# A change to a kernel

A Trainium2 kernel in raw Bass. Each change is traced through the code before it is run; then its result is given, and at the end why.

## The inputs

From the reference program:

~~~python
kernel_name = 'mk_conv_attn_hybrid_d2_conv_nchw128_r4_519542'
~~~

The reference program's inputs, by name, type and shape:

~~~text
x: float32 [8, 32, 16, 16]
L0_conv_offset_w: float32 [18, 32, 3, 3]
L0_conv_offset_b: float32 [18]
L0_conv_weight: float32 [32, 32, 3, 3]
L0_conv_bias: float32 [32]
L1_attn_W_in: float32 [32, 128]
L1_attn_W_delta: float32 [64, 64]
L1_attn_W_B: float32 [64, 64]
L1_attn_W_C: float32 [64, 64]
L1_attn_W_out: float32 [64, 32]
L1_attn_A: float32 [64, 64]
L1_attn_D: float32 [64]
L1_ffn_ffn_w1: float32 [33, 19, 32, 128]
L1_ffn_ffn_b1: float32 [33, 19, 128]
L1_ffn_ffn_w2: float32 [33, 19, 128, 32]
L1_ffn_ffn_b2: float32 [33, 19, 32]
L1_ffn_wq: float32 [33, 19, 32, 32]
L1_ffn_wk: float32 [33, 19, 32, 32]
L1_ffn_wv: float32 [33, 19, 32, 32]
L1_ffn_wo: float32 [33, 19, 32, 32]
L1_ffn_attn_mask: bool [33, 19]
L1_ffn_ffn_mask: bool [33, 19]
~~~

## The kernel

This version passes the check below. Parts that the changes do not touch are left out, as marked.

~~~python
from contextlib import ExitStack
import concourse.bass as bass
from concourse import mybir
B, C, HW = 8, 32, 256
SIDE = 16
PAIRS, HALVES = 4, 2
TAPS = 9
OFFS = 2 * TAPS
DI = 64
LAYERS, OPS, HID = 33, 19, 128
TOK = HALVES * HW
SEQ = PAIRS * HW
GN_EPS = 1e-5
BANK = 512
GROUPS, PER = 4, 16
BATCH, BATCHES = 14, 4
LAST = BATCH * BATCHES
CHUNKS, PLACES, STEP = 4, 16, 8
def columns(sizes):
    at, out = 0, {}
    for name, size in sizes:
        out[name] = (at, at + size)
        at += size
    return out, at
CONST, CONST_W = columns([("offset_b", 1), ("conv_b", 1), ("level", SIDE), ("ident", 128),
                          ("centre", 128), ("pairs", PAIRS), ("onehot", HALVES * (2 * PER - 1)), ("grid", TOK)])
SSM, SSM_W = columns([("w_xs", PAIRS * DI), ("w_delta", 128), ("w_b", 128), ("w_c", 128),
                      ("w_gate", PAIRS * HALVES * 128), ("w_out", HALVES * C), ("a", DI)])
def hybrid_kernel(nc, x, const, offset_w, conv_w, ssm_w, spread_w, masks, steps, w_attn, w_up, w_down, out):
    f32, bf16, i32, u32, u8 = (mybir.dt.float32, mybir.dt.bfloat16, mybir.dt.int32, mybir.dt.uint32, mybir.dt.uint8)
    ALU = mybir.AluOpType
    ACT = mybir.ActivationFunctionType
    AX = mybir.AxisListType
    SCALE = 1.0 / C ** 0.5
    ctx = ExitStack()
    with ctx:
        def sb(name, shape, dt=f32):
            return ctx.enter_context(nc.sbuf_tensor(name, shape, dt))
        def sem(name):
            return ctx.enter_context(nc.semaphore(name))
# ... lines 41 to 44 left out
        zero_bf = sb("zero_bf", [128, BANK], bf16)
        chosen = sb("chosen", [128, 3 * PER - 1])
        part = {n: cst[:, a:b] for n, (a, b) in CONST.items()}
        ident = part["ident"]
# ... lines 49 to 65 left out
        POOL = 45312
        pool = sb("pool", [128, POOL])
        used = {"conv": 0, "ssm": 0, "ffn": 0}
        def region(phase, n):
            a = used[phase]
            used[phase] = a + n
            assert used[phase] <= POOL
            return pool[:, a:a + n]
        PADDED = SIDE + 2
        HATS = 8 * 6 * SIDE
# ... lines 76 to 91 left out
        RING = 2 * BATCH
# ... lines 93 to 96 left out
        crossed = region("ssm", 2 * SEQ)
# ... lines 98 to 129 left out
        ps = ctx.enter_context(nc.psum_tensor("ps", [128, 8 * BANK], f32))
        def bank(i, n=1):
            return ps[:, i * BANK:(i + n) * BANK]
        SLOTS = 3
        def on_pool(e):
            return 2 <= e < DI - 4
        def on_dve_upto(e):
            return sum(not on_pool(i) for i in range(e + 1))
        def on_pool_upto(e):
            return sum(on_pool(i) for i in range(e + 1))
        def cross_upto(b, i):
            if b < BATCHES - 1:
                return min(32 * CHUNKS, 32 * CHUNKS * (i + 1) // 9)
            return (18, 36, 56, 78, 102, 128)[i]
        def chunks_done(b, i):
            before = cross_upto(b, i - 1) if i else 0
            return [k for k in range(CHUNKS) if before < 32 * (k + 1) <= cross_upto(b, i)]
        def place_in_batch(e):
            b, i = divmod(e - BATCH - 2, BATCH)
            if b >= BATCHES - 1:
                return BATCHES - 1, e - BATCH * BATCHES - 2
            return b, i
        def slot(e):
            return bank(2 + 2 * ((e + 2) % SLOTS), 2)
# ... lines 154 to 168 left out
        delta_done, xs_done, b_done, gate_in_done, c_done = map(
            sem, ["delta_done", "xs_done", "b_done", "gate_in_done", "c_done"])
        xs_ready, gate_ready, row0_picks_ready = sem("xs_ready"), sem("gate_ready"), sem("row0_picks_ready")
        part_rest, bx_ready, c_ready = map(sem, ["part_rest", "bx_ready", "c_ready"])
        part_ready = [sem(f"part_ready{p}") for p in range(3)]
        stack_in = [sem(f"stack_in{g}") for g in range(GROUPS)]
        delta_copied, pool_dbx_ready = sem("delta_copied"), sem("pool_dbx_ready")
        delta_spread, da_ready, dbx_ready, scanned, prod_ready, y_done = map(
            sem, ["delta_spread", "da_ready", "dbx_ready", "scanned", "prod_ready", "y_done"])
        cross_zeroed, c_placed_ready, cross_done, cross_copied, pick_done, batch_gated = map(
            sem, ["cross_zeroed", "c_placed_ready", "cross_done", "cross_copied", "pick_done", "batch_gated"])
        late_gate_in, late_gate_ready = sem("late_gate_in"), sem("late_gate_ready")
        places_ready, rows_done, rows_ready, blocks_ready, weights_ready = map(
            sem, ["places_ready", "rows_done", "rows_ready", "blocks_ready", "weights_ready"])
        gated_ready, mix_done, last_prod_ready, table_input = map(
            sem, ["gated_ready", "mix_done", "last_prod_ready", "table_input"])
# ... lines 185 to 200 left out
        ROWS = 3
        def sampling_chunk(dve, it, j):
            dve.wait_ge(hat_ready, it + 1)
            if it:
                dve.wait_ge(samp_turned, 6 * (it - 1) + 2 * j + 2)
            now = hat[:, it, :, 2 * j:2 * j + 2, :]
            dve.tensor_tensor(samp[j].rearrange("p c (y x) -> p c y x", y=SIDE),
                              now[:, :, 0, :].unsqueeze(3).broadcast_to([128, 8, SIDE, SIDE]),
                              now[:, :, 1, :].unsqueeze(2).broadcast_to([128, 8, SIDE, SIDE]),
                              ALU.mult).then_inc(samp_made[j], 1)
        def column_half(c):
            return slice(c * BANK, (c + 1) * BANK)
        def turn_bank(q):
            return 4 if q == PAIRS - 1 else 2
        def hold(eng, semaphore, value):
            eng.wait_ge(semaphore, value)
            eng.sem_inc(held, 1)
        def load_control(eng, regs):
            eng.load(regs, ctl[0:1, 0:4])
            eng.sem_inc(ctl_read, 1)
        def store(eng, half):
            eng.dma_start(out[half], fin[:, half * HW:(half + 1) * HW]).then_inc(out_stored, 16)
        def control_registers(eng, tag):
            return [eng.alloc_register(f"{tag}_{n}") for n in ("layer", "op", "attn", "ffn")]
        def counters(eng, tag):
            regs = [eng.alloc_register(f"{tag}_{n}") for n in ("steps", "attns", "ffns")]
            for r in regs:
                eng.reg_mov(r, 0)
            return regs
        @block.sync
        def _(sp):
# ... lines 232 to 240 left out
            for p, groups in ((0, (0, 1)), (1, (0, 1)), (2, (0, 1)), (0, (2,)), (1, (2,)), (2, (2,)),
                              (0, (3,)), (1, (3,)), (2, (3,))):
                sp.wait_ge(part_ready[p], 2)
                for g in groups:
                    sp.dma_start(stack[32 * p:32 * p + 32, g * SEQ:(g + 1) * SEQ],
                                 pieces[p][32 * g:32 * g + 32, :]).then_inc(stack_in[g], 16)
            regs = control_registers(sp, "sp")
# ... lines 248 to 251 left out
            with sp.While(lambda: sp.snap(layer) < LAYERS):
                with sp.If(sp.snap(steps_done) > 0):
                    hold(sp, step_over, sp.snap(steps_done))
                sp.reg_add(steps_done, steps_done, 1)
                at = sp.snap(sp.snap(layer) * OPS + sp.snap(op), min_val=0, max_val=LAYERS * OPS - 1)
                sp.dma_start(wup, w_up[bass.ds(at, 1), :, :].rearrange("o c n -> (o c) n").unsqueeze(0)
                             .broadcast_to([PAIRS, C, HID + 1])).then_inc(w_up_in, 16)
                sp.dma_start(wdn, w_down[bass.ds(at, 1), :, :].rearrange("o c n -> (o c) n")).then_inc(w_down_in, 16)
                hold(sp, w_up_in, sp.snap(steps_done) * 16)
                hold(sp, w_down_in, sp.snap(steps_done) * 16)
# ... lines 262 to 267 left out
        def _(pool_e):
            pool_e.memset(ones[:, :], 1.0).then_inc(table_input, 1)
            pool_e.memset(eps[:, :], GN_EPS).then_inc(eps_set, 1)
            pool_e.memset(zero_bf[:, :], 0.0).then_inc(zero_set, 1)
            pool_e.memset(xpad, 0.0).then_inc(pad_zeroed, 1)
            pool_e.wait_ge(spread_in, 16)
# ... lines 274 to 280 left out
            pool_e.tensor_copy(row0_picks[:, :].rearrange("p (k d) -> p k d", k=GROUPS * HALVES),
                               ident.rearrange("p (k j) -> p k j", j=PER)[:, :, 0].unsqueeze(2)
                               .broadcast_to([128, GROUPS * HALVES, DI])).then_inc(row0_picks_ready, 1)
            pool_e.memset(by_place[:, DI:], 0.0).then_inc(places_ready, 1)
            pool_e.tensor_copy(by_place[:, 0:DI].rearrange("p (j g) -> p j g", g=GROUPS),
                               ident.rearrange("p (g b j) -> p b j g", g=GROUPS, b=HALVES)[:, 0]).then_inc(places_ready, 1)
            pool_e.memset(w_gate_late[:, :], 0.0).then_inc(weights_ready, 1)
            pool_e.wait_ge(places_ready, 2)
            for b in range(BATCHES + 1):
                pool_e.tensor_copy(by_row[:, b * 128:(b + 1) * 128].rearrange("p (m k) -> p m k", k=PLACES),
                                   by_place[:, b * BATCH:b * BATCH + PLACES].unsqueeze(1)
                                   .broadcast_to([128, 8, PLACES])).then_inc(places_ready, 1)
            pool_e.wait_ge(ssmw_in, 16)
            pool_e.tensor_copy(a_cols[:, :], wt["a"]).then_inc(weights_ready, 1)
            by_pair = wt["w_gate"].rearrange("p (q a g b j) -> p q a b g j", q=PAIRS, a=HALVES, g=GROUPS, b=HALVES)
            pool_e.tensor_copy(gate_cols.rearrange("p (q j g) -> p q g j", q=PAIRS, g=GROUPS),
                               by_pair[:, :, 0, 0]).then_inc(weights_ready, 1)
            pool_e.wait_ge(weights_ready, 3)
            by_e = gate_cols.rearrange("p (q e) -> p q e", q=PAIRS)
            for b in range(BATCHES):
                at = b * PAIRS * PLACES
                pool_e.tensor_copy(w_gate[:, at:at + PAIRS * PLACES].rearrange("p (q i) -> p q i", q=PAIRS),
                                   by_e[:, :, b * BATCH:b * BATCH + PLACES]).then_inc(weights_ready, 1)
            for half in range(HALVES):
                to = w_gate_late[:, half * 128:(half + 1) * 128].rearrange("p (q b n) -> p q b n", q=PAIRS, b=HALVES)
                pool_e.tensor_copy(to[:, :, half, 0:DI - LAST].rearrange("p q (j g) -> p q g j", g=GROUPS),
                                   by_pair[:, :, half, half, :, LAST // GROUPS:]).then_inc(weights_ready, 1)
            pool_e.wait_ge(ln_out, 1)
            pool_e.memset(c_placed, 0.0).then_inc(cross_zeroed, 1)
            pool_e.memset(crossed, 0.0).then_inc(cross_zeroed, 1)
            pool_e.wait_ge(rows_ready, 1)
            pool_e.wait_ge(blocks_ready, 1)
            pool_e.tensor_tensor(w_mix[:, :].rearrange("p (b m c) -> p b m c", b=BATCHES, c=C),
                                 out_rows[:, 0:BATCHES * C].rearrange("p (b c) -> p b c", c=C).unsqueeze(2)
                                 .broadcast_to([128, BATCHES, 8, C]),
                                 blocks[:, :].unsqueeze(1).unsqueeze(3).broadcast_to([128, BATCHES, 8, C]),
                                 ALU.mult).then_inc(weights_ready, 1)
            pool_e.tensor_tensor(w_mix_late[:, :].rearrange("p (a q c) -> p q a c", a=HALVES, q=PAIRS),
                                 out_rows[:, BATCHES * C:].unsqueeze(1).unsqueeze(1)
                                 .broadcast_to([128, PAIRS, HALVES, C]),
                                 blocks[:, :].rearrange("p (q a) -> p q a", a=HALVES).unsqueeze(3)
                                 .broadcast_to([128, PAIRS, HALVES, C]), ALU.mult).then_inc(weights_ready, 1)
            pool_e.wait_ge(c_ready, 1)
            pool_e.wait_ge(cross_zeroed, 2)
            for half in range(HALVES):
                rows = slice(DI * half, DI * half + DI)
                if half:
                    pool_e.wait_ge(c_placed_ready, 2)
                for r in range(2):
                    pool_e.tensor_copy(
                        c_placed[rows, :].rearrange("p (b r u i) -> p b r u i", r=2, u=4, i=STEP)[:, :, r, 2 * half + r, :],
                        cn[rows, :].rearrange("p (b r i) -> p b r i", r=2, i=STEP)[:, :, r, :]).then_inc(c_placed_ready, 1)
            pool_e.wait_ge(c_placed_ready, 4)
            pool_e.wait_ge(bx_ready, 1)
            for e in range(DI):
                if on_pool(e):
                    n = on_pool_upto(e) - 1
                    pool_e.wait_ge(delta_copied, n + 1)
                    if e >= 3:
                        pool_e.wait_ge(scanned, e - 2)
                    pool_e.tensor_tensor(dbx[e % 3], bx, delta_wide[n % 2], ALU.mult).then_inc(pool_dbx_ready, 1)
            for e in range(LAST, DI - 2):
                pool_e.wait_ge(scanned, e + 1)
                of = state[e % RING]
                pool_e.tensor_tensor(of, of, cn, ALU.mult).then_inc(prod_ready, 1)
            pool_e.wait_ge(scanned, DI - 1)
            of = state[(DI - 2) % RING]
            for c in range(2):
                pool_e.tensor_tensor(of[:, column_half(c)], of[:, column_half(c)], cn[:, column_half(c)],
                                     ALU.mult).then_inc(late_prod_ready, 1)
            pool_e.wait_ge(mix_done, 1)
            pool_e.memset(wbd, 0.0).then_inc(wbd_zeroed, 1)
        @block.scalar
        def _(act):
            def bring_in(function, n):
                act.activation(unused[:, 0:1], ones[:, :], function).then_inc(act_step, 1)
                act.wait_ge(act_step, n)
            act.wait_ge(table_input, 1)
            bring_in(ACT.Sqrt, 1)
            act.wait_ge(eps_set, 1)
            act.wait_ge(gn_var, 2)
            act.activation(gsd[:, :], mv[:, :, 1], ACT.Sqrt, bias=eps[:, :]).then_inc(gn_sd, 1)
            def evacuate_filters(n):
                half, side = divmod(n, 2)
                for two in range(2):
                    act.wait_ge(z_done, 2 * n + two + 1)
                    act.activation(zs[:, half, 2 * two:2 * two + 2, side, :], bank(3 + 2 * two, 2)
                                   .rearrange("p (q k) -> p q k", q=2)[:, :, 0:TAPS * C], ACT.Copy).then_inc(z_ready, 1)
            def hats(i):
                act.wait_ge(hat_abs, i + 1)
                v = hat[:, i, :, :, :].rearrange("p c o y -> p (c o y)")
                act.activation(v, v, ACT.Relu, bias=1.0, scale=-1.0).then_inc(hat_ready, 1)
            evacuate_filters(0)
            evacuate_filters(1)
            hats(0)
            evacuate_filters(2)
            evacuate_filters(3)
            act.wait_ge(rows_done, 1)
            act.activation(out_rows[:, :], bank(0)[:, 0:(BATCHES + 1) * C], ACT.Copy).then_inc(rows_ready, 1)
            hats(1)
            for it in range(HALVES * ROWS):
                for j in range(3):
                    if it:
                        act.wait_ge(chunk_summed, 3 * (it - 1) + j + 1)
                    for side in range(2):
                        s = 2 * j + side
                        act.wait_ge(samp_turned, 6 * it + s + 1)
                        act.activation(sampT[j][:, 2 * side:2 * side + 2].rearrange("p q h n -> p (q h n)"),
                                       bank(2 + 2 * (s % 3), 2), ACT.Copy).then_inc(turned_ready, 1)
                    if j == 0 and 0 < it < HALVES * ROWS - 1:
                        hats(it + 1)
            def layer_norm(n):
                act.wait_ge(ln_cen, n + 1)
                act.activation(sq[:, :], bank(1), ACT.Square).then_inc(ln_sq, 1)
                act.wait_ge(ln_var, n + 1)
                act.activation(root[:, :], bank(2)[:, 0:16], ACT.Sqrt, bias=eps[:, :]).then_inc(ln_sd, 1)
            layer_norm(0)
            bring_in(ACT.Silu, 2)
            act.wait_ge(xs_done, 1)
            act.activation(xs, bank(4, 2), ACT.Copy).then_inc(xs_ready, 1)
            act.wait_ge(gate_in_done, 1)
            act.activation(gate, bank(6, 2), ACT.Silu).then_inc(gate_ready, 1)
            for c in range(2):
                act.wait_ge(delta_done, c + 1)
                act.activation(pieces[0][:, column_half(c)], bank(2 + c), ACT.Copy).then_inc(part_ready[0], 1)
            for c in range(2):
                act.wait_ge(part_rest, c + 1)
                act.activation(pieces[1][:, column_half(c)], rest[:, column_half(c)], ACT.Copy)\
                   .then_inc(part_ready[1], 1)
            bring_in(ACT.Exp, 3)
            act.wait_ge(c_done, 2)
            act.activation(cn, bank(4, 2), ACT.Copy).then_inc(c_ready, 1)
            def copy_cross(b, k):
                pair, side = divmod(k, 2)
                act.wait_ge(cross_done, CHUNKS * b + k + 1)
                if b:
                    act.wait_ge(pick_done, 2 * (b - 1) + pair + 1)
                to = crossed[:, pair * SEQ:(pair + 1) * SEQ].rearrange("p (i s q c) -> p s q c i", i=STEP, s=2, q=PAIRS)
                act.activation(to[:, side, :, 0:BATCH, :],
                               bank((k + 1) % 2)[:, 0:PAIRS * BATCH * STEP].rearrange("p (q c i) -> p q c i", q=PAIRS, i=STEP),
                               ACT.Copy).then_inc(cross_copied, 1)
            act.wait_ge(cross_zeroed, 2)
            act.wait_ge(weights_ready, 2)
            for e in range(DI):
                j, g = divmod(e, GROUPS)
                act.wait_ge(delta_spread, e + 1)
                if on_pool(e):
                    n = on_pool_upto(e) - 1
                    if n >= 2:
                        act.wait_ge(pool_dbx_ready, n - 1)
                    act.activation(delta_wide[n % 2], slot(e), ACT.Copy).then_inc(delta_copied, 1)
                    act.wait_ge(delta_copied, n + 1)
                else:
                    act.wait_ge(dbx_ready, on_dve_upto(e))
                decay = slot(e).rearrange("p (q n) -> p q n", q=PAIRS)
                act.activation(decay[:, :, 1:HW], decay[:, :, 1:HW], ACT.Exp,
                               scale=a_cols[:, PER * g + j:PER * g + j + 1]).then_inc(da_ready, 1)
                act.activation(decay[:, :, 0], zero_bf[:, 0:PAIRS], ACT.Copy).then_inc(da_ready, 1)
                if e >= BATCH + 2:
                    b, i = place_in_batch(e)
                    for k in chunks_done(b, i):
                        copy_cross(b, k)
            act.wait_ge(late_gate_in, 1)
            act.activation(gate_late, bank(2)[:, 0:HW], ACT.Silu).then_inc(late_gate_ready, 1)
            bring_in(ACT.Sqrt, 4)
            layer_norm(1)
            regs = control_registers(act, "act")
            steps_done, attns, ffns = counters(act, "act")
            act.wait_ge(ctl_ready, 1)
            load_control(act, regs)
            with act.While(lambda: act.snap(regs[0]) < LAYERS):
                act.reg_add(steps_done, steps_done, 1)
                with act.If(act.snap(regs[2]) > 0):
                    a = act.snap(attns)
                    at = act.snap(act.snap(regs[0]) * OPS + act.snap(regs[1]), min_val=0, max_val=LAYERS * OPS - 1)
                    act.dma_start(wat, w_attn[bass.ds(at, 1), :, :].rearrange("o c n -> (o c) n").unsqueeze(0)
                                  .broadcast_to([PAIRS, C, 128])).then_inc(w_attn_in, 16)
                    act.activation(unused[:, 1:2], ones[:, :], ACT.Exp).then_inc(exp_table, 1)
                    act.wait_ge(exp_table, a + 1)
                    act.wait_ge(qkv_done, 3 * a + 1)
                    act.activation(qs, bank(0), ACT.Copy).then_inc(qv_ready, 1)
                    act.wait_ge(qkv_done, 3 * a + 3)
                    act.activation(vs, bank(2), ACT.Copy).then_inc(qv_ready, 1)
                    for q in range(PAIRS):
                        act.wait_ge(max_ready, PAIRS * a + q + 1)
                        if q >= 2:
                            act.wait_ge(probT_done, PAIRS * a + q - 1)
                        for c in range(4):
                            i = 4 * q + c
                            act.activation(es[q % 2][:, c, :], bank(4 + 2 * (q % 2), 2)[:, c * HW:(c + 1) * HW],
                                           ACT.Exp, bias=nm[:, i:i + 1], scale=SCALE,
                                           accum_out=sm[:, i:i + 1]).then_inc(exp_done, 1)
                    act.wait_ge(ri_turn_done, a + 1)
                    act.activation(ri_turned, bank(1), ACT.Copy).then_inc(ri_turned_ready, 1)
                    act.reg_add(attns, attns, 1)
                with act.If(act.snap(regs[3]) > 0):
                    f = act.snap(ffns)
                    act.activation(unused[:, 2:3], ones[:, :], ACT.Relu).then_inc(relu_table, 1)
# ... lines 479 to 493 left out
        def _(dve):
            made = [0]
            def step(ins):
                ins.then_inc(dve_step, 1)
                made[0] += 1
            def settle():
                dve.wait_ge(dve_step, made[0])
# ... lines 501 to 519 left out
            dve.wait_ge(const_in, 16)
            dve.tensor_reduce(blocks[:, :], ident.rearrange("p (m k) -> p m k", k=PLACES), AX.X, ALU.add)\
               .then_inc(blocks_ready, 1)
            dve.wait_ge(off_done, 1)
            dve.scalar_tensor_tensor(off, bank(2), part["offset_b"], part["grid"], ALU.add, ALU.add)\
               .then_inc(off_ready, 1)
            def distances(i):
                kk, half = divmod(i, HALVES)
                pos = bank(1)[:, half * HW:(half + 1) * HW].rearrange("p (c o) -> p c o", c=8)[:, :, 6 * kk:6 * kk + 6]
                v = hat[:, i, :, :, :]
                dve.tensor_tensor(v, pos.unsqueeze(3).broadcast_to([128, 8, 6, SIDE]),
                                  part["level"].unsqueeze(1).unsqueeze(1).broadcast_to([128, 8, 6, SIDE]),
                                  ALU.subtract).then_inc(hat_diff, 1)
                dve.wait_ge(hat_diff, i + 1)
                flat = v.rearrange("p c o y -> p (c o y)")
                dve.scalar_tensor_tensor(flat, flat, -1.0, flat, ALU.mult, ALU.max).then_inc(hat_abs, 1)
# ... lines 536 to 544 left out
            def layer_norm(n, dst):
                dve.wait_ge(ln_sq, n + 1)
                step(dve.tensor_copy(cen[:, :], bank(1)))
                dve.wait_ge(ln_sd, n + 1)
                step(dve.reciprocal(inv[:, :], root[:, :]))
                settle()
                dve.tensor_copy(inv_wide[:, :].rearrange("p (k c) -> p k c", k=16),
                                inv[:, :].unsqueeze(2).broadcast_to([128, 16, C])).then_inc(ln_inv, 1)
                dve.wait_ge(ln_turned, n + 1)
                return dve.tensor_tensor(dst[:, :], cen[:, :], bank(2), ALU.mult)
# ... lines 555 to 577 left out
            def added(e):
                dve.wait_ge(delta_spread, e + 1)
                if e >= 3:
                    dve.wait_ge(scanned, e - 2)
                dve.tensor_tensor(dbx[e % 3], bx, slot(e), ALU.mult).then_inc(dbx_ready, 1)
            def may_scan(e):
                if on_pool(e):
                    dve.wait_ge(pool_dbx_ready, on_pool_upto(e))
                else:
                    dve.wait_ge(dbx_ready, on_dve_upto(e))
                dve.wait_ge(da_ready, 2 * e + 2)
                if e >= RING:
                    dve.wait_ge(cross_done, CHUNKS * ((e - RING) // BATCH + 1))
            def gate_batch(b):
                dve.wait_ge(gate_ready, 1)
                dve.wait_ge(pick_done, 2 * b + 2)
                mine = gate[:, 2 * 128 * b:2 * 128 * (b + 1)]
                dve.tensor_tensor(mine, bank(0)[:, 0:2 * 128], mine, ALU.mult).then_inc(batch_gated, 1)
            added(0)
            for e in range(DI - 1):
# ... lines 598 to 600 left out
                dve.tensor_tensor_scan(state[e % RING], slot(e), dbx[e % 3], 0.0, ALU.mult, ALU.add)\
                   .then_inc(scanned, 1)
                if e >= 2 * BATCH and e % BATCH == 0:
                    gate_batch(e // BATCH - 2)
            may_scan(DI - 1)
            last = state[(DI - 1) % RING]
            for c in range(2):
# ... lines 608 to 611 left out
                dve.tensor_tensor(last[:, column_half(c)], last[:, column_half(c)], cn[:, column_half(c)],
                                  ALU.mult).then_inc(last_prod_ready, 1)
            gate_batch(BATCHES - 1)
            dve.wait_ge(late_gate_ready, 1)
            dve.wait_ge(y_done, 1)
# ... lines 617 to 650 left out
            def publish(n):
                dve.tensor_copy(ctl[:, 1:2], idx[:, 0:1]).then_inc(ctl_words, 1)
                dve.wait_ge(ctl_step, 6 * n + 5)
                dve.tensor_copy(ctl[:, 0:1], cur[:, :]).then_inc(ctl_words, 1)
                dve.wait_ge(ctl_words, 2 * n + 2)
                dve.wait_ge(ctl_step, 6 * n + 6)
                dve.sem_inc(ctl_ready, 1)
                dve.load(regs, ctl[0:1, 0:4])
# ... lines 659 to 674 left out
                    def attention_step(ins):
                        ins.then_inc(attn_step, 1)
                        chain[0] += 1
                        dve.wait_ge(attn_step, 5 * a + chain[0])
                    def maxima(q):
                        dve.wait_ge(score_done, PAIRS * a + q + 1)
                        m = slice(4 * q, 4 * q + 4)
                        attention_step(dve.tensor_reduce(mx[:, m], bank(4 + 2 * (q % 2), 2)
                                                         .rearrange("p (c k) -> p c k", c=4), AX.X, ALU.max))
                        dve.tensor_scalar(nm[:, m], mx[:, m], -SCALE, None, ALU.mult).then_inc(max_ready, 1)
                    def turned(q):
                        dve.wait_ge(probT_done, PAIRS * a + q + 1)
                        dve.tensor_copy(pt[q % 2], bank(turn_bank(q), 2)).then_inc(probT_ready, 1)
# ... lines 688 to 720 left out
        def _(pe):
            def quad(q):
                return slice(C * q, C * q + C)
            def offset_taps(taps):
                for t in taps:
                    dy, dx = divmod(t, 3)
                    ins = pe.matmul(bank(2), offw[:, t * 128:(t + 1) * 128], xpad[:, :, dy:dy + SIDE, dx:dx + SIDE],
                                    start=t == 0, stop=t == TAPS - 1)
                return ins
            def filters(n):
                half, side = divmod(n, 2)
                for q in range(PAIRS):
                    if n == 2 and q == 0:
# ... lines 734 to 736 left out
                    if n and q % 2 == 0:
                        pe.wait_ge(z_ready, 2 * n - 1 + q // 2)
                    px = xn[quad(q), half * HW + side * 128:half * HW + side * 128 + 128]
                    ins = pe.matmul(bank(3 + q)[:, 0:TAPS * C], px, convw[quad(q), :], start=True, stop=True)
                    if q % 2:
                        ins.then_inc(z_done, 1)
            def turn_out_rows():
                pe.wait_ge(ssmw_in, 16)
                pe.wait_ge(places_ready, 2 + BATCHES + 1)
                for b in range(BATCHES + 1):
                    ins = pe.matmul(bank(0)[:, b * C:(b + 1) * C],
                                    by_row[:, b * 128:(b + 1) * 128], wt["w_out"][:, 0:C], start=True, stop=True)
                ins.then_inc(rows_done, 1)
            def keep_warm(n, at=7):
                for _ in range(n):
                    pe.matmul(bank(at), zero_bf[:, 0:128], zero_bf[:, :], start=True, stop=True)
            pe.wait_ge(zero_set, 1)
            keep_warm(20)
# ... lines 755 to 762 left out
            for c in range(4):
                ins = pe.transpose(bank(1)[:, c * 128:(c + 1) * 128], off[:, c * 128:(c + 1) * 128], ident)
            ins.then_inc(offT_done, 1)
            for n in range(1, 4):
                filters(n)
            pe.wait_ge(z_ready, 8)
            def turn(it, j):
                pe.wait_ge(samp_made[j], it + 1)
                for side in range(2):
                    s = 2 * j + side
                    if 6 * it + s >= 3:
                        pe.wait_ge(turned_ready, 6 * it + s - 2)
                    for q in range(2):
                        for hh in range(2):
                            for t in range(2):
                                at = q * BANK + hh * HW + t * 128
                                ins = pe.transpose(bank(2 + 2 * (s % 3), 2)[:, at:at + 128],
                                                   samp[j][:, 4 * t + 2 * side + q, hh * 128:hh * 128 + 128], ident)
                    ins.then_inc(samp_turned, 1)
            def tap_sum(it, j):
                kk, half = divmod(it, HALVES)
                k = 3 * kk + j
                pe.wait_ge(turned_ready, 6 * it + 2 * j + 2)
                for hh in range(2):
                    for q in range(PAIRS):
                        ins = pe.matmul(bank(0)[quad(q), half * HW:(half + 1) * HW],
                                        zs[:, half, q, hh, k * C:(k + 1) * C],
                                        sampT[j][:, q, hh, :], start=False, stop=False)
                ins.then_inc(chunk_summed, 1)
            chunks = [(it, j) for it in range(HALVES * ROWS) for j in range(3)]
            for n, chunk in enumerate(chunks):
                turn(*chunk)
                if n == 0:
                    pe.wait_ge(x_in, 16 * HALVES)
                    pe.wait_ge(rows_ready, 1)
                    pe.matmul(bank(0), ident, xq[:, :], start=True, stop=False)
                if n:
                    tap_sum(*chunks[n - 1])
            tap_sum(*chunks[-1])
            pe.matmul(bank(0), zero_bf[:, 0:128], zero_bf[:, :], start=False, stop=True).then_inc(conv_done, 1)
            def layer_norm(n, src):
                pe.wait_ge(ln_in, n + 1)
                pe.matmul(bank(1), part["centre"], src[:, :], start=True, stop=True).then_inc(ln_cen, 1)
                keep_warm(4)
                pe.wait_ge(ln_sq, n + 1)
                for c in range(4):
                    ins = pe.matmul(bank(2)[:, PAIRS * c:PAIRS * (c + 1)], sq[:, c * 128:(c + 1) * 128], part["pairs"],
                                    start=True, stop=True)
                ins.then_inc(ln_var, 1)
                keep_warm(4)
                pe.wait_ge(ln_inv, n + 1)
                for c in range(4):
                    ins = pe.transpose(bank(2)[:, c * 128:(c + 1) * 128], inv_wide[:, c * 128:(c + 1) * 128], ident)
                ins.then_inc(ln_turned, 1)
            layer_norm(0, t1)
            def project(at, weights, inc):
                for c in range(2):
                    pe.matmul(bank(at + c), weights, xs[:, column_half(c)], start=True, stop=True).then_inc(inc, 1)
            pe.wait_ge(weights_ready, 3 + BATCHES)
            pe.wait_ge(ln_out, 1)
            for q in range(PAIRS):
                for half in range(HALVES):
                    ins = pe.matmul(bank(4, 2)[DI * half:DI * half + DI, q * HW:(q + 1) * HW],
                                    wt["w_xs"][:, q * DI:(q + 1) * DI], tn[:, half * HW:(half + 1) * HW],
                                    start=True, stop=True)
            ins.then_inc(xs_done, 1)
            tokens = tn[:, :].rearrange("p (h s w r) -> p s w h r", h=HALVES, s=2, w=8)
            for b in range(BATCHES):
                for s in range(2):
                    ins = pe.matmul(bank(6 + b // 2)[DI * s:DI * s + DI, (b % 2) * HW:(b % 2 + 1) * HW],
                                    w_gate[:, b * DI:(b + 1) * DI], tokens[:, s], start=True, stop=True)
            ins.then_inc(gate_in_done, 1)
            pe.wait_ge(xs_ready, 1)
# ... lines 836 to 840 left out
            def spread_row0(g):
                for p in range(3):
                    for c in range(2):
                        if g == 0:
                            pe.wait_ge(part_ready[p], c + 1)
                        ins = pe.matmul(slot(g)[:, column_half(c)], row0_picks[:, g * 128:(g + 1) * 128],
                                        pieces[p][:, column_half(c)], start=p == 0, stop=p == 2)
                ins.then_inc(delta_spread, 1)
            def spread_delta(e):
                j, g = divmod(e, GROUPS)
                if e == 0:
                    pe.wait_ge(gate_ready, 1)
                if e == 1:
                    pe.wait_ge(part_rest, 2)
                if e == 2:
                    pe.wait_ge(c_ready, 1)
                if e >= SLOTS:
                    pe.wait_ge(scanned, e - SLOTS + 1)
                if j == 0:
                    spread_row0(g)
                    return
                if j == 1:
                    pe.wait_ge(stack_in[g], 16 * 3)
                for c in range(2):
                    ins = pe.matmul(slot(e)[:, column_half(c)], picks[:, j * 128:(j + 1) * 128],
                                    stack[0:96, g * SEQ + c * BANK:g * SEQ + (c + 1) * BANK], start=True, stop=True)
                ins.then_inc(delta_spread, 1)
            in_ring = states.rearrange("p (e q t) -> p e q t", e=RING, q=PAIRS)
            def cross(b, at):
                k, rest_at = divmod(at, 32)
                pair, side = divmod(k, 2)
                q, rest_at = divmod(rest_at, 8)
                r, c = divmod(rest_at, 4)
                if rest_at == 0 and q == 0:
                    if k == 1 and b:
                        pe.wait_ge(batch_gated, b)
                    if CHUNKS * b + k >= 2:
                        pe.wait_ge(cross_copied, CHUNKS * b + k - 1)
                t0 = side * 128 + (pair * 4 + c) * 16 + r * STEP
                first = (b % 2) * BATCH
                col = (q * HW + t0) // STEP * 32
                ins = pe.matmul(bank((k + 1) % 2)[quad(c), q * BATCH * STEP:(q + 1) * BATCH * STEP],
                                c_placed[:, col:col + 32], in_ring[:, first:first + BATCH, q, t0:t0 + STEP],
                                start=r == 0, stop=r == 1)
                if at % 32 == 31:
                    ins.then_inc(cross_done, 1)
            def pick(b, pair, places):
                pe.wait_ge(cross_copied, CHUNKS * b + CHUNKS)
                for i in places:
                    at = (pair * STEP + i) * 128
                    ins = pe.matmul(bank(0)[:, pair * 128:(pair + 1) * 128].rearrange("p (x i) -> p x i", i=STEP)[:, :, i],
                                    crossed[:, at:at + 128], ident.rearrange("p (x i) -> p x i", i=STEP)[:, :, i],
                                    start=True, stop=True)
                if i == STEP - 1:
                    ins.then_inc(pick_done, 1)
            def add_late(e, q):
                n = e - LAST
                return pe.matmul(bank(3)[quad(q), 0:HW], chosen[:, PER - 1 - n:3 * PER - 1 - n],
                                 state[e % RING][:, q * HW:(q + 1) * HW], start=False, stop=e == DI - 1)
            mix = bank(1).rearrange("p (h s w r) -> p s w h r", h=HALVES, s=2, w=8)
            def mix_batch(b):
                pe.wait_ge(batch_gated, b + 1)
                for s in range(2):
                    at = (2 * b + s) * 128
                    pe.matmul(mix[:, s], w_mix[:, at:at + 128], gate[:, b * HW:(b + 1) * HW],
                              start=False, stop=False)
            for e in range(DI):
                spread_delta(e)
                if e == BATCH + 2:
                    pe.wait_ge(c_placed_ready, 4)
                if e >= BATCH + 2:
                    b, i = place_in_batch(e)
                    done = cross_upto(b, i - 1) if i else 0
                    if i == 0:
                        pe.wait_ge(scanned, BATCH * (b + 1))
                    for at in range(done, cross_upto(b, i)):
                        cross(b, at)
                    if b < BATCHES - 1 and i >= 10:
                        pair, two = divmod(i - 10, 2)
                        pick(b, pair, range(STEP // 2 * two, STEP // 2 * (two + 1)))
            pe.wait_ge(scanned, DI - 2)
            pe.wait_ge(weights_ready, 7 + BATCHES)
            for half in range(HALVES):
                ins = pe.matmul(bank(2)[:, 0:HW], w_gate_late[:, half * 128:(half + 1) * 128],
                                tn[:, half * HW:(half + 1) * HW], start=half == 0, stop=half == 1)
            ins.then_inc(late_gate_in, 1)
            pe.wait_ge(chosen_ready, 2)
            pe.matmul(bank(3)[:, 0:HW], zero_bf[:, 0:128], zero_bf[:, 0:HW], start=True, stop=False)
            for e in range(LAST, DI - 2):
                if e == DI - 4:
                    for pair in range(2):
                        pick(BATCHES - 1, pair, range(STEP))
                    pe.matmul(bank(1), zero_bf[:, 0:128], zero_bf[:, :], start=True, stop=False)
                    for b in range(BATCHES - 1):
                        mix_batch(b)
                pe.wait_ge(prod_ready, e - LAST + 1)
                for q in range(PAIRS):
                    add_late(e, q)
            for c in range(2):
                pe.wait_ge(late_prod_ready, c + 1)
                pe.wait_ge(last_prod_ready, c + 1)
                for e in (DI - 2, DI - 1):
                    for q in (2 * c, 2 * c + 1):
                        ins = add_late(e, q)
            ins.then_inc(y_done, 1)
            mix_batch(BATCHES - 1)
            pe.wait_ge(gated_ready, 1)
            for half in range(HALVES):
                ins = pe.matmul(bank(1)[:, half * HW:(half + 1) * HW], w_mix_late[:, half * 128:(half + 1) * 128],
                                gate_late, start=False, stop=half == 1)
            ins.then_inc(mix_done, 1)
            layer_norm(1, t2)
            regs = control_registers(pe, "pe")
            steps_done, attns, ffns = counters(pe, "pe")
            def first_token(n):
                pe.wait_ge(h_ready, n)
                pe.matmul(bank(3)[0:1, 0:32], h[:, 0:1], ident[:, 0:C], start=True, stop=True).then_inc(row_done, 1)
            first_token(1)
            keep_warm(14)
            pe.wait_ge(ctl_ready, 1)
            load_control(pe, regs)
            with pe.While(lambda: pe.snap(regs[0]) < LAYERS):
                pe.reg_add(steps_done, steps_done, 1)
                keep_warm(10)
                with pe.If(pe.snap(regs[2]) > 0):
                    a = pe.snap(attns)
                    keep_warm(9)
                    pe.wait_ge(bd_ready, PAIRS * a + PAIRS)
                    pe.wait_ge(h_ready, 1 + a + pe.snap(ffns))
                    for w in range(2):
                        pe.matmul(bank(w), wbd[:, w, :], h[:, :], start=True, stop=True).then_inc(qkv_done, 1)
                    for c in range(4):
                        ins = pe.matmul(bank(2)[:, c * 128:(c + 1) * 128], h[:, c * 128:(c + 1) * 128], wbd[:, 2, :],
                                        start=True, stop=True)
                    ins.then_inc(qkv_done, 1)
                    pe.wait_ge(qv_ready, 2 * a + 1)
                    pe.wait_ge(k_ready, a + 1)
                    def scores(q):
                        if q >= 2:
                            pe.wait_ge(exp_done, 16 * a + 4 * q - 4)
                        for half in range(HALVES):
                            for t in range(2):
                                c0 = half * HW + t * 128
                                ins = pe.matmul(bank(4 + 2 * (q % 2) + half)[:, t * HW:(t + 1) * HW],
                                                qs[quad(q), c0:c0 + 128], ks[quad(q), half * HW:(half + 1) * HW],
                                                start=True, stop=True)
                        ins.then_inc(score_done, 1)
                    def turn_probabilities(q):
                        pe.wait_ge(exp_done, 16 * a + 4 * q + 4)
                        if 0 < q < PAIRS - 1:
                            pe.wait_ge(probT_ready, PAIRS * a + q)
                        for half in range(HALVES):
                            for kt in range(2):
                                for t in range(2):
                                    at = ((half * 2 + kt) * 2 + t) * 128
                                    ins = pe.transpose(bank(turn_bank(q), 2)[:, at:at + 128],
                                                       es[q % 2][:, 2 * half + t, kt * 128:kt * 128 + 128], ident)
                        ins.then_inc(probT_done, 1)
                    def values_times_probabilities(q0):
                        pe.wait_ge(probT_ready, PAIRS * a + q0 + 2)
                        for half in range(HALVES):
                            for kt in range(2):
                                for q in (q0, q0 + 1):
                                    v0 = (2 * half + kt) * 128 + C * q
                                    ins = pe.matmul(bank(0)[quad(q), half * HW:(half + 1) * HW], vs[:, v0:v0 + C],
                                                    pt[q % 2][:, (2 * half + kt) * HW:(2 * half + kt + 1) * HW],
                                                    start=kt == 0, stop=kt == 1)
                        return ins
# ... lines 1009 to 1019 left out
                    for c in range(4):
                        ins = pe.transpose(bank(1)[:, c * 128:(c + 1) * 128], ri_wide[:, c * 128:(c + 1) * 128], ident)
                    ins.then_inc(ri_turn_done, 1)
                    values_times_probabilities(2).then_inc(pv_done, 1)
                    keep_warm(4)
                    pe.wait_ge(head_ready, a + 1)
                    pe.matmul(bank(1), wbd[:, 3, :], ot, start=True, stop=True).then_inc(attn_out, 1)
                    keep_warm(4)
                    pe.reg_add(attns, attns, 1)
                with pe.If(pe.snap(regs[3]) > 0):
                    f = pe.snap(ffns)
                    pe.wait_ge(w_up_in, pe.snap(steps_done) * 16)
                    pe.wait_ge(h_ready, 1 + pe.snap(attns) + f)
                    pe.matmul(bank(1)[:, 0:1], wup[quad(0), 0:HID], h[quad(0), 0:1], start=True, stop=True)\
                      .then_inc(first_up_done, 1)
                    for q in range(PAIRS):
                        pe.matmul(bank(4 + q), wup[quad(q), 0:HID], h[quad(q), :], start=True, stop=True)\
                          .then_inc(up_done, 1)
                    pe.wait_ge(w_down_in, pe.snap(steps_done) * 16)
                    pe.wait_ge(first_relu, f + 1)
                    pe.matmul(bank(3)[0:1, 0:C], first_hid[:, :], wdn[:, 0:C], start=True, stop=False)
                    pe.matmul(bank(3)[0:1, 0:C], wup[quad(0), HID:HID + 1], ident[quad(0), 0:C], start=False, stop=True)\
                      .then_inc(row_done, 1)
                    for q in range(PAIRS):
                        pe.wait_ge(act_relu, PAIRS * f + q + 1)
                        ins = pe.matmul(bank(0)[quad(q), :], wdn[:, 0:C], hid[:, q, :], start=True, stop=True)
                    ins.then_inc(down_done, 1)
                    pe.reg_add(ffns, ffns, 1)
# ... lines 1048 to 1052 left out
def _constants(np):
# ... lines 1054 to 1065 left out
    return {"pairs": pairs, "onehot": onehot.reshape(128, -1), "level": np.tile(level, (128, 1)),
            "ident": np.eye(128, dtype=np.float32), "centre": centre,
            "grid": grid.reshape(128, TOK)}
def _packed(np, where, width, parts):
    out = np.zeros((128, width), np.float32)
    for name, (a, b) in where.items():
        out[:, a:b] = parts[name]
    return out
def kernel(**inputs):
# ... lines 1075 to 1079 left out
    def quad_rows(a):
        return np.tile(a, (PAIRS, 1))
    def block_diagonal(a, n):
        out = np.zeros((n, a.shape[0], n, a.shape[1]), a.dtype)
        for i in range(n):
            out[i, :, i] = a
        return out.reshape(n * a.shape[0], n * a.shape[1])
    def group_columns(a):
        bd = block_diagonal(a, HALVES).reshape(128, HALVES, GROUPS, PER)
        return bd.transpose(0, 2, 1, 3).reshape(128, 128)
# ... lines 1090 to 1105 left out
    ssm = {"w_xs": block_diagonal(w_in[:, :DI], PAIRS), "w_delta": group_columns(g["L1_attn_W_delta"]),
           "w_b": block_diagonal(g["L1_attn_W_B"], HALVES), "w_c": block_diagonal(g["L1_attn_W_C"], HALVES),
           "w_gate": block_diagonal(w_gate.reshape(C, -1), PAIRS),
           "w_out": w_out.reshape(128, HALVES * C), "a": np.tile(g["L1_attn_A"].T, (HALVES, 1))}
# ... lines 1110 to 1115 left out
    arrays = {
# ... lines 1117 to 1120 left out
        "spread_dram": np.tile(np.eye(32, dtype=np.float32), (3, 1)).astype(ml_dtypes.bfloat16),
# ... lines 1122 to 1126 left out
    aps = [nc.dram_tensor(k, a.shape, mybir.dt.from_np(a.dtype), kind="ExternalInput").ap() for k, a in arrays.items()]
    out = nc.dram_tensor("out_dram", (B, C, HW), mybir.dt.float32, kind="ExternalOutput").ap()
# ... lines 1129 to 1133 left out
~~~

## The check

Each version is built for the chip and then run in the instruction-level simulator with its race detector on. The run must end, and the outputs must be finite and agree with the reference within bounds. A version can fail by a data race, a semaphore race, a deadlock, NaN or inf, wrong values, a read of memory that it has not written, or a refusal by the build. The simulator fills memory that was never written with NaN and refuses most reads of bytes that still belong to an earlier tile.

## Change 1, to the kernel above

~~~diff
--- before.py
+++ after.py
@@ -904,6 +904,10 @@
                     at = (2 * b + s) * 128
                     pe.matmul(mix[:, s], w_mix[:, at:at + 128], gate[:, b * HW:(b + 1) * HW],
                               start=False, stop=False)
+            def keep_busy(n):
+                for _ in range(n):
+                    pe.matmul(bank(0)[:, PAIRS * BATCH * STEP:BANK], zero_bf[:, 0:128],
+                              zero_bf[:, PAIRS * BATCH * STEP:BANK], start=True, stop=True)
             for e in range(DI):
                 spread_delta(e)
                 if e == BATCH + 2:
@@ -918,6 +922,8 @@
                     if b < BATCHES - 1 and i >= 10:
                         pair, two = divmod(i - 10, 2)
                         pick(b, pair, range(STEP // 2 * two, STEP // 2 * (two + 1)))
+                if e < LAST + 2:
+                    keep_busy(10)
             pe.wait_ge(scanned, DI - 2)
             pe.wait_ge(weights_ready, 7 + BATCHES)
             for half in range(HALVES):
~~~

### Trace

1. The diff, hunk by hunk.
 - Hunk 1 defines `keep_busy(n)`: n matmuls into `bank(0)[:, 448:512]` (`PAIRS * BATCH * STEP` = 4·14·8 = 448), stationary `zero_bf[:, 0:128]`, moving `zero_bf[:, 448:512]`, `start=True, stop=True`. It has no wait and no increment.
 - Hunk 2 calls `keep_busy(10)` at the end of every trip with e < 58, after `spread_delta`, `cross` and `pick`.

2. Operands. `zero_bf` is [128, 512] bf16. The moving slice has 64 columns and the output is 128 partitions × 64 fp32, bytes 1792 to 2047 of bank 0. One bank, legal shape. `pe.wait_ge(zero_set, 1)` precedes all this, so the zeros are written. No build fault appears.

3. Who uses bank 0 in the loop? `cross` writes `bank((k + 1) % 2)`: k = 1 and 3 go to bank 0, k = 0 and 2 to bank 1. Its columns end at 448. `pick` writes columns 0:256 of bank 0. ACT's `copy_cross` reads columns 0:448 and DVE's `gate_batch` reads 0:256. The bytes of the new matmuls overlap none of these.

4. Are disjoint bytes enough for accumulation? The Trainium skill's page on PSUM states that a first-flag matmul clears the written bits of the whole 2 KiB bank over every quadrant it writes. Here that is all four quadrants of bank 0. So no `cross` pair (r=0 with start, r=1 without) may be open in bank 0 across a call.

5. Trip boundaries for b = 0: `128 * (i + 1) // 9` gives 14, 28, 42, 56, 71, 85, 99, 113, 128.
 - i = 0 (e = 16): stops at 14, k = 0, bank 1, untouched.
 - i = 2 (e = 18): at 28..41 issued. at = 32..41 has k = 1, bank 0. The last two have rest 8 and 9: q = 1, r = 0, c = 0 and 1. Their r = 1 partners are at = 44 and 45, on the next trip.
 - `keep_busy(10)` runs between them and clears the bits. At e = 19, at = 44 with `start=False` in quadrant 0 finds the bits clear over columns 112:224 and overwrites. The first STEP's contribution is lost.
 - i = 6 stops at 99 (k = 3, c = 0..2 open), i = 7 at 113 (c = 0 open). The same loss occurs, and again for b = 1 and 2.
 The lost products are state times C, finite and not generally zero; they reach y through `crossed`, `pick` and the gate. On a chip, wrong values follow on every schedule.

6. Last batch, b = 3: `(18, 36, 56, ...)`. At e = 58 the condition `e < LAST + 2` is already false, so no call lands inside that batch.

7. Does anything order the new writes against bank 0's readers? Take e = 20, i = 4, at 56..70. at = 63 increments `cross_done` to 2, then seven bank 1 matmuls follow, then ten bank 0 matmuls. ACT at e = 20 does `act.wait_ge(cross_done, CHUNKS * b + k + 1)`, value 2, and reads 448 columns of bank 0. The PE waits for that copy only through `pe.wait_ge(cross_copied, CHUNKS * b + k - 1)`: at k = 3 it asks for 2, and at = 96 is reached only at e = 22. Nothing between the copy and the burst at e = 20 orders them.

8. Another reader: at e = 29 (i = 13) the second pair's last pick raises `pick_done` to 2, and the burst follows directly. DVE, after scan 28, has `dve.wait_ge(pick_done, 2 * b + 2)` and then reads `bank(0)[:, 0:2 * 128]`. The PE's guard, `pe.wait_ge(batch_gated, b)`, comes only at k = 1 of the next batch. So a TensorE write and a VectorE read share bank 0 in all quadrants, unordered. The PSUM page calls such a pair a collision whether or not the columns are disjoint.

9. Bursts before e = 16: what else reads bank 0? The B projection and `bx` are in left-out lines, so whether DVE still reads bank 0 at e = 0 is not shown. `c_ready` is waited for at e = 2 and says nothing of `bx`.

10. Deadlock: the matmuls hold no semaphore, and no count changes. `bank(0)[:, 448:512]` is never read in this phase, so no NaN or stale read arises from it.

11. Weighing. Two faults stand. On a chip, the cleared written bits give wrong numbers from e = 18. The unordered PE write beside the ACT and DVE reads of bank 0 is a PSUM bank conflict, which is met while running, before any comparison. Forecast: the run stops on the bank conflict; if only overlapping bytes were tested, wrong values would remain.

Verdict before the run: it fails with a data race (chance of passing: 4 in 100).

### Result

The version failed with a data race.

~~~text
PsumBankConflict: PSUM bank conflict (core 0): PE WRITE(ps) and the earlier DVE READ(ps) both use PSUM bank 0, partitions 0-31, and nothing orders them: the earlier instruction is DVE instruction #54 and engine PE is only synchronized with DVE instructions through #53.
Prior Instruction I-1214 : DVE TensorTensor wait:S[b_done]>=2 out=[dt.float32@pool_set:[[45312, 128], [1, 1024]]] in=[dt.float32@pool_set+44288:[[45312, 128], [1, 1024]], dt.float32@ps_set:[[4096, 128], [1, 1024]]] op=AluOpType.mult  update:S[bx_ready]++1
Current Instruction I-2344 :  PE Matmult out=[dt.float32@ps_set+448:[[4096, 128], [1, 64]]] in=[dt.bfloat16@zero_bf_set+448:[[512, 128], [1, 64]], dt.bfloat16@zero_bf_set:[[512, 128], [1, 128]]] start_tensor_calc=True stop_tensor_calc=True tile_size=(128, 128) tile_position=(0, 0) 
~~~

## Trying a fix

The message pairs PE I-2344, which writes 64 columns at `ps+448`, with DVE I-1214 (#54), which waits for `b_done` 2, reads 1024 columns from `ps` offset 0, that is banks 0 and 1, and raises `bx_ready`. PE is ordered only through DVE #53. Step 9 left this reader open: no printed PE line before the first burst waits for `bx_ready`. The call of `keep_busy(10)` with its `bank(0)` target set it off, and steps 5, 7 and 8 give that target's other faults. A repair needs a bank that PE owns during each burst. A wait for `bx_ready` would cure one reader only. `slot(e)`, after the waits in `spread_delta`, is such a bank, and the following spread starts it afresh.

~~~diff
--- before.py
+++ after.py
@@ -857,4 +857,6 @@
                 if e >= SLOTS:
                     pe.wait_ge(scanned, e - SLOTS + 1)
+                if e < LAST + 2:
+                    keep_busy(10, slot(e))
                 if j == 0:
                     spread_row0(g)
@@ -905,7 +907,7 @@
                     pe.matmul(mix[:, s], w_mix[:, at:at + 128], gate[:, b * HW:(b + 1) * HW],
                               start=False, stop=False)
-            def keep_busy(n):
+            def keep_busy(n, to):
                 for _ in range(n):
-                    pe.matmul(bank(0)[:, PAIRS * BATCH * STEP:BANK], zero_bf[:, 0:128],
+                    pe.matmul(to[:, PAIRS * BATCH * STEP:BANK], zero_bf[:, 0:128],
                               zero_bf[:, PAIRS * BATCH * STEP:BANK], start=True, stop=True)
             for e in range(DI):
@@ -923,6 +925,4 @@
                         pair, two = divmod(i - 10, 2)
                         pick(b, pair, range(STEP // 2 * two, STEP // 2 * (two + 1)))
-                if e < LAST + 2:
-                    keep_busy(10)
             pe.wait_ge(scanned, DI - 2)
             pe.wait_ge(weights_ready, 7 + BATCHES)
~~~

Each burst now stands behind the waits that already free `slot(e)` for its spread: `gate_ready`, `part_rest`, `c_ready`, then `scanned`. The spread's first matmul in each bank has its start flag, so cleared bits and zeros do no harm, and `cross` pairs in banks 0 and 1 stay whole. No count or space changes. What remains is a hidden left-out reader of a slot, which the spread itself would already meet; a pass is very likely. Chance of passing: 95 in 100.

The patched version passed the check.

The pass confirms that the bursts in `slot(e)` meet no conflict in the simulator; the patched version was not run on a chip. It cures the fault and keeps ten matmuls for each e < 58, but each burst now follows its own trip's waits that free `slot(e)` and comes before the spread, where the change had put it after the trip's work and ahead of the next trip's waits. The forecast's "which the spread itself would already meet" overlooks that spreads wait for `part_ready` at e = 0 and `stack_in[g]` at j = 1 after the burst.

## Why change 1 failed

The rule, from the Trainium skill's PSUM page, is that two engines need order on a shared bank and quadrant, even at disjoint columns. Before the change, the loop's first bank 0 write was `cross` at k = 1, e = 18, behind `scanned` waits that follow the product on DVE.

On a chip, accesses that overlap in time raise a collision and can corrupt the read; that overlap was not run.

The trace in hindsight. The forecast was right. Steps 7 and 8 decided it: they found the same kind of bank 0 conflict, but with later readers, ACT's copy at e = 20 and DVE's `gate_batch` after scan 28. The reported pair is earlier, the `bx` product against a burst before e = 3. Step 9 left that open because the B projection lines are left out; the message settles it.

Step 10 is false where it says that `bank(0)[:, 448:512]` is never read in this phase. The `bx` product reads all 512 columns of bank 0, and nothing orders that read before the reported burst.

The run stopped before it could show the fault of step 5 or the later conflicts of steps 7 and 8, and the patched version takes the bursts out of bank 0 altogether. Step 11 expected only wrong values to remain if only overlapping bytes were tested. That is false too: the reported pair overlaps in columns 448 to 511, so a test of overlapping bytes would still have met an unordered pair. For the same reason this run does not show whether disjoint columns alone would be reported.

To carry over. When filler matmuls are added to a PSUM bank, check from the first trip that every other engine's access to the same bank and quadrants is ordered before or after them, and that no accumulation group is open there when a first-flag matmul clears its bits; unused columns protect against neither.
